# A change to a kernel

A Trainium2 kernel in raw Bass. Each change is traced through the code before it is run; then its result is given, and at the end why.

## The inputs

From the reference program:

~~~python
kernel_name = 'mk_conv_preact_d2_conv_nchw256_r2_8e9379'
~~~

The reference program's inputs, by name, type and shape:

~~~text
x: float32 [16, 128, 32, 32]
L0_conv_router_w: float32 [8, 256]
L0_conv_fused_w: float32 [1024, 16, 3, 3]
L0_conv_shared_w: float32 [128, 16, 1, 1]
L0_conv_gn_shared_g: float32 [128]
L0_conv_gn_shared_b: float32 [128]
L0_conv_expert_g: float32 [8, 128]
L0_conv_expert_b: float32 [8, 128]
L1_conv_qkv_w: float32 [384, 128]
L1_conv_qkv_b: float32 [384]
L1_conv_proj_w: float32 [128, 128]
L1_conv_proj_b: float32 [128]
L1_conv_cpb_w1: float32 [128, 2]
L1_conv_cpb_b1: float32 [128]
L1_conv_cpb_w2: float32 [8, 128]
L1_conv_dw_w: float32 [128, 1, 7, 7]
~~~

## The kernel

This version passes the check below. Parts that the changes do not touch are left out, as marked.

~~~python
from contextlib import ExitStack
import concourse.bass as bass
from concourse import mybir
F32 = mybir.dt.float32
F16 = mybir.dt.float16
BF16 = mybir.dt.bfloat16
I32 = mybir.dt.int32
U32 = mybir.dt.uint32
ALU = mybir.AluOpType
ACT = mybir.ActivationFunctionType
AX = mybir.AxisListType
B, C, H, W = 16, 128, 32, 32
PIX = H * W
HALF = PIX // 2
E = 8
TOP = 2
QD = 32
Q = C // QD
HEADS, HD = 8, 16
WS = 8
TOK = WS * WS
ROWS = H // WS
WROW = PIX // ROWS
PAIRS = (PIX // TOK) // 2
PAD = 3
HP = H + 2 * PAD
DWK = 7
TAP_RING = 3
HANK = 64
SLOT = B * HP
EPS = 1e-5
BN = float(1.0 / (1.0 + 1e-5) ** 0.5)
REL = 2 * WS - 1
GC = C // E
SH = 2 * 3 * GC
WPAD = W + 2
RUN = H * WPAD + W
WQ, WK, WV, WP, WSH = (C * n for n in range(5))
RWM = 5 * C
RWS = RWM + E
CW2 = RWS + E
EXG = CW2 + HEADS
EXB = EXG + E
VEC = EXB + E
SHG, SHB, BQ, BK, BV, BP = range(VEC, VEC + 6)
WCOLS = VEC + 6
AV4, AV16, OM = 0, C, 2 * C
PM = 2 * C + QD
CCOLS = PM + 2
ID, ID2, SEL, EYE, ONE, TBL = 0, C, 2 * C, 2 * C + 4 * C, 2 * C + 4 * C + B, 2 * C + 4 * C + B + C
TABLE = WS * REL * WS
TCOLS = TBL + TABLE
G_CONV, G_QKV, G_IMAGE = 6, 8, 16
SM_SETUP, SM_IMAGE = 4, PAIRS + 2
P_QK = 2
P_Y = 3
P_X = 5
SEMS = """
w_loaded x_loaded0 x_loaded1 x_loaded2 x_loaded3
setup_dve setup_act setup_pe setup_pool
xin_loaded xn_saved rows_loaded xn_done chosen chosen_w g_ready
y_copied bn_done aggr_done squares_done sums_done sm_ready setup_read group_read group_square group_var
rstd_done coef_scale coef_shift coefs_done silu_done sum_shared sum_first xr_done
xw_done xr_saved x1_loaded q_hi k_hi q_lo k_lo q_saved k_split k_split_hi k_saved stacked0 stacked1
v_done v_turned v_hi vt_done vt_saved vp_done s_ready s_max mx_done c_hi c_lo ct_done st_ready exp_done pv_done
recip_done o_done acc_done acc_saved
tap_zero tap_loaded0 tap_loaded1 tap_loaded2 tap_hi tap_lo tap_ready dw_ready dw_copied pe_turned acc_loaded out_done stored settled_sp settled_pool settled_dve
""".split()
def program(nc, x, wa, wx, dw, l1, cst, tmp, out):
    with ExitStack() as ctx:
        def sb(name, shape, dt=F32):
            return ctx.enter_context(nc.sbuf_tensor(name, shape, dt))
        def bank(name):
            return ctx.enter_context(nc.psum_tensor(name, [C, 512], F32))
        vt = sb("vt", [C, QD * SLOT])
        vt16 = vt[:, :].bitcast(F16).rearrange("p (i b c y) -> p i b c y", i=2, b=B, c=QD)
        pe_t = vt[:, :].rearrange("p (i b c y) -> p i b c y", i=2, b=B, c=QD)[:, :, :, :, 0:H // 2]
        vst = sb("vst", [C, 2, QD, HP], F16)
        xall = vt[:, 0:B * PIX].rearrange("p (b n) -> p b n", b=B)
        xsh = sb("xsh", [SH, TOP, H + 1, WPAD])
        y = sb("y", [C, 3, PIX])
        tc = y[:, :, :].rearrange("p k n -> p (k n)")
        xin = sb("xin", [C, PIX])
        xn = sb("xn", [C, H + 2, WPAD])
        xr = sb("xr", [C, PIX])
        x1 = sb("x1", [C, PIX])
        xw = sb("xw", [C, PIX])
        vn = sb("vn", [C, PIX])
        vtmp = sb("vtmp", [C, PIX])
        o = sb("o", [C, PIX])
        qhl = sb("qhl", [C, 2, PIX], F16)
        khl = sb("khl", [C, 2, PIX], F16)
        kpar = sb("kpar", [C, 2, 2 * PAIRS, 2, TOK], F16)
        stack = sb("stack", [C, 3 * Q * PIX // 2])
        qs = stack[:, 0:Q * PIX // 2].bitcast(F16).rearrange("p (i n) -> p i n", i=Q)
        ks = stack[:, Q * PIX // 2:].bitcast(F16).rearrange("p (i n) -> p i n", i=Q)
        TAPS = 2 * DWK * 2 * QD
        taps = stack[:, 0:TAP_RING * TAPS].rearrange("p (s n) -> p s n", s=TAP_RING)
        taps16 = stack[:, TAP_RING * TAPS:2 * TAP_RING * TAPS].bitcast(F16).rearrange("p (s t n) -> p s t n", s=TAP_RING, t=2)
        pt = sb("pt", [C, 2, 2, Q, TOK])
        vp = sb("vp", [C, 2 * PAIRS, Q, QD])
        wsel = sb("wsel", [SH, TOP, 2 * C])
        w = sb("w", [C, WCOLS])
        cc = sb("cc", [C, CCOLS])
        bias = sb("bias", [C, Q * C], F16)
        sel = sb("sel", [C, Q * C], BF16)
        ident2 = sb("ident2", [C, C], F16)
        identb = sb("identb", [C, C], BF16)
        rec = sb("rec", [C, WROW])
        gn0 = sb("gn0", [C, 2, B])
        route = sb("route", [C, B, 4])
        rnum = sb("rnum", [1, B * 4], I32)
        st = sb("st", [C, 6, 6])
        mv = sb("mv", [C, 3, 2])
        sq = sb("sq", [C, 3])
        gs = sb("gs", [C, 3, 2])
        var = sb("var", [C, 3])
        rstd = sb("rstd", [C, 3])
        power = sb("power", [C, 2, 2 * B])
        gb = sb("gb", [C, 2, 3])
        coef = sb("coef", [C, 2, 3])
        shift = sb("shift", [C, 3])
        coef2 = sb("coef2", [C, 2])
        mx = sb("mx", [C, HEADS])
        cm = sb("cm", [C, 2 * HEADS], BF16)
        ct = sb("ct", [C, C], BF16)
        btot = sb("btot", [C, 1])
        sst = sb("sst", [C, 2 * B, 6])
        smv = sb("smv", [C, B, 2])
        ssq = sb("ssq", [C, B])
        sva = sb("sva", [C, B])
        sgs = sb("sgs", [C, B, 2])
        srs = sb("srs", [C, 2 * B])
        rs = sb("rs", [B, 64])
        rb = sb("rb", [B, B, 4])
        ri = sb("ri", [B, 8], U32)
        l1s = sb("l1s", [3, C])
        hb = o[:, 0:TABLE]
        free = [y[:, n, :] for n in range(3)] + [xin[:, :], xr[:, :], x1[:, :], xw[:, :], o[:, :]]
        free += [t[:, :, :].rearrange("p t n -> p (t n)").bitcast(F32) for t in (qhl, khl)]
        free.append(pt[:, :, :, :, :].rearrange("p s w i n -> p (s w i n)"))
        free.append(xn[:, :, :].rearrange("p h w -> p (h w)")[:, 0:PIX])
        for t in (kpar[:, :, :, :, :].rearrange("p t w a m -> p (t w a m)").bitcast(F32),
                  vp[:, :, :, :].rearrange("p w i c -> p (w i c)")):
            free += [t[:, 0:PIX], t[:, PIX:2 * PIX]]
        acc = free[0:B]
        g = [bank("g0"), bank("g1")]
        sbk = [bank("s0"), bank("s1")]
        tbk = [bank("t0"), bank("t1")]
        pvb = bank("pv")
        sm = bank("sm")
        smb = sm[:, :].bitcast(BF16)
        xs = nc.dram_tensor("xs", [C, (H + 2) * WPAD], F32).ap()
        sq_d = nc.dram_tensor("sq_d", [2, C, PIX], F16).ap()
        sk_d = nc.dram_tensor("sk_d", [2, C, 2 * PIX], F16).ap()
        acc_d = nc.dram_tensor("acc_d", [B, C, PIX], F32).ap()
        sem = {n: ctx.enter_context(nc.semaphore(n)) for n in SEMS}
        tap_loaded = [sem[f"tap_loaded{n}"] for n in range(TAP_RING)]
        stacked = [sem["stacked0"], sem["stacked1"]]
        x_loaded = [sem[f"x_loaded{n}"] for n in range(4)]
        def use_base(b):
            last = isinstance(b, int) and b == B - 1
            return 2 * G_CONV + G_QKV + G_IMAGE * b - (G_CONV if last else 0)
        def conv_use(j):
            if isinstance(j, int) and j < 2:
                return (G_CONV + G_QKV) * j
            return use_base(j - 2)
        def qkv_use(j):
            if isinstance(j, int) and j == 0:
                return G_CONV
            last = isinstance(j, int) and j == B - 1
            return use_base(j - 1) + (0 if last else G_CONV)
        def proj_use(b):
            if isinstance(b, int) and b >= B - 2:
                return use_base(b) + (G_QKV if b == B - 2 else 0)
            return use_base(b) + G_CONV + G_QKV
        LAST_USE = proj_use(B - 1) + 2
        def small_slots(b):
            names = [f"max{p}" for p in range(PAIRS)]
            if not (isinstance(b, int) and b >= B - 2):
                names.insert(P_Y + 1, "gn_y")
                names.append("gn_x")
            return {n: k for k, n in enumerate(names)}
        def sm_use(b, name):
            before = SM_IMAGE * b - (2 if isinstance(b, int) and b == B - 1 else 0)
            return SM_SETUP + 5 + small_slots(b)[name] + before
        def images(eng, step):
            step(0, True, True, True)
            with eng.Fori(1, B - 3) as b:
                step(b, True, True, True)
            step(B - 3, True, True, False)
            step(B - 2, True, False, False)
            step(B - 1, False, False, False)
        block = ctx.enter_context(nc.Block())
        @block.sync
        def _(sp):
            xb = x.rearrange("b c h w -> c b (h w)")
            sp.dma_start(w[:, :], wa).then_inc(sem["w_loaded"], 16)
            sp.dma_start(cc[:, :], cst).then_inc(sem["w_loaded"], 16)
            sp.dma_start(tc[:, 0:TCOLS], tmp).then_inc(sem["w_loaded"], 16)
            sp.dma_start(l1s[:, :], l1).then_inc(sem["w_loaded"], 16)
            for n in range(4):
                sp.dma_start(xall[:, 4 * n:4 * n + 4, :], xb[:, 4 * n:4 * n + 4, :]).then_inc(x_loaded[n], 16)
            def save_qk(j):
                sp.wait_ge(sem["q_lo"], 2 * j + 2)
                sp.sem_inc(sem["settled_sp"], 1)
                if not (isinstance(j, int) and j == 0):
                    sp.wait_ge(sem["stacked1"], 96 * j)
                    sp.sem_inc(sem["settled_sp"], 1)
                sp.dma_start(sq_d.rearrange("t c n -> c t n"), qhl[:, :, :]).then_inc(sem["q_saved"], 16)
                sp.wait_ge(sem["k_split_hi"], j + 1)
                sp.sem_inc(sem["settled_sp"], 1)
                sp.wait_ge(sem["k_split"], j + 1)
                sp.sem_inc(sem["settled_sp"], 1)
                sp.dma_start(sk_d.rearrange("t c n -> c t n"),
                             kpar[:, :, :, :, :].rearrange("p t w a m -> p t (w a m)")).then_inc(sem["k_saved"], 16)
            def stack_qk(j, half):
                if half == 0:
                    sp.wait_ge(sem["q_saved"], 16 * j + 16)
                    sp.sem_inc(sem["settled_sp"], 1)
                    sp.wait_ge(sem["k_saved"], 16 * j + 16)
                    sp.sem_inc(sem["settled_sp"], 1)
                if not (isinstance(j, int) and j == 0):
                    sp.wait_ge(sem["st_ready"], PAIRS * (j - 1) + PAIRS // 2 * (half + 1))
                    sp.sem_inc(sem["settled_sp"], 1)
                n, m = HALF * half, 2 * HALF * half
                for part, t in enumerate((0, 1, 0)):
                    sp.dma_start(qs[QD * part:QD * part + QD, :, n:n + HALF],
                                 sq_d[t, :, n:n + HALF].rearrange("(i c) n -> c i n", i=Q)).then_inc(stacked[half], 16)
                for part, t in enumerate((0, 0, 1)):
                    sp.dma_start(ks[QD * part:QD * part + QD, :, m:m + 2 * HALF],
                                 sk_d[t, :, m:m + 2 * HALF].rearrange("(i c) n -> c i n", i=Q)).then_inc(stacked[half], 16)
            def image_acc(b):
                return acc_d[b] if isinstance(b, int) else acc_d[bass.ds(b, 1)].rearrange("b c n -> c (b n)")
            def save_xr(j):
                sp.wait_ge(sem["xr_done"], j + 1)
                sp.sem_inc(sem["settled_sp"], 1)
                sp.dma_start(image_acc(j), xr[:, :]).then_inc(sem["xr_saved"], 16)
            def load_x1(b):
                sp.wait_ge(sem["acc_saved"], 16 * b)
                sp.sem_inc(sem["settled_sp"], 1)
                sp.wait_ge(sem["xr_saved"], 16 * b + 16)
                sp.sem_inc(sem["settled_sp"], 1)
                sp.dma_start(x1[:, :], image_acc(b)).then_inc(sem["x1_loaded"], 16)
            def place_v(b):
                sp.wait_ge(sem["vt_done"], b + 1)
                sp.sem_inc(sem["settled_sp"], 1)
                images16 = vt[:, :].bitcast(F16).rearrange("p (i n) -> p i n", i=2)
                for part in range(2):
                    for i in range(2):
                        dst = images16[C // 2 * part:C // 2 * (part + 1), i, bass.ds(b * QD * HP, QD * HP)]
                        src = vst[C // 2 * i:C // 2 * (i + 1), part, :, :].rearrange("p c y -> p (c y)")
                        sp.dma_start(dst, src).then_inc(sem["vt_saved"], 16)
            def save_acc(b):
                sp.wait_ge(sem["acc_done"], 2 * b + 2)
                sp.sem_inc(sem["settled_sp"], 1)
                sp.dma_start(image_acc(b), x1[:, :]).then_inc(sem["acc_saved"], 16)
            def step(b, has1, has2, has3):
                place_v(b)
                load_x1(b)
                if has1:
                    save_qk(b + 1)
                    stack_qk(b + 1, 0)
                if has2:
                    save_xr(b + 2)
                if has1:
                    stack_qk(b + 1, 1)
                save_acc(b)
# ... lines 269 to 287 left out
        def _(pool):
# ... lines 289 to 315 left out
            def load_x(j):
                if not (isinstance(j, int) and j == 0):
                    pool.wait_ge(sem["sum_shared"], j)
                    pool.sem_inc(sem["settled_pool"], 1)
                src = x[j] if isinstance(j, int) else x[bass.ds(j, 1)]
                src = src.rearrange("c h w -> c (h w)") if isinstance(j, int) else src.rearrange("b c h w -> c (b h w)")
                pool.dma_start(xin[:, :], src).then_inc(sem["xin_loaded"], 16)
            def load_rows(j):
                pool.wait_ge(sem["xn_saved"], 16 * j + 16)
                pool.sem_inc(sem["settled_pool"], 1)
                for k in range(TOP):
                    e = pool.value_load(rnum[0:1, bass.ds(4 * j + 2 + k, 1)], min_val=0, max_val=E - 1)
                    size = (H + 2) * WPAD
                    for s in range(2):
                        src = bass.AP(xs.tensor, e * (GC * size) + s * WPAD, [[1, 3], [size, GC], [1, RUN]])
                        dst = xsh[SH // 2 * s:SH // 2 * (s + 1), k, :, :].rearrange("p h w -> p (h w)")[:, 0:RUN]
                        pool.dma_start(dst, src).then_inc(sem["rows_loaded"], 16)
            def rsqrt(j, n, count):
                pool.wait_ge(sem["group_var"], 2 * j + n + 1)
                nc.gpsimd.tensor_tensor(rstd[:, 0:count], var[:, 0:count], power[:, 0, 0:count],
                                        ALU.pow).then_inc(sem["rstd_done"], 1)
            def step(b, has1, has2, has3):
                pool.wait_ge(sem["v_turned"], b + 1)
                pool.sem_inc(sem["settled_pool"], 1)
# ... lines 340 to 345 left out
                nc.gpsimd.tensor_tensor(rows[:, 1], src, rows[:, 0], ALU.subtract).then_inc(sem["vt_done"], 1)
                if has2:
                    rsqrt(b + 2, 0, 3)
                if has3:
                    choose(b + 3)
                    load_x(b + 3)
                if has3:
                    load_rows(b + 3)
                if has2:
                    rsqrt(b + 2, 1, 1)
            load_x(0)
# ... lines 357 to 372 left out
        def _(act):
# ... lines 374 to 397 left out
            def copy_y(j, k):
                u = conv_use(j)
                if k == 0:
                    if isinstance(j, int) and j == 0:
                        act.wait_ge(sem["setup_dve"], 33)
                    else:
                        act.wait_ge(sem["xr_done"], j)
                for h in range(2):
                    act.wait_ge(sem["g_ready"], u + 2 * k + h + 1)
                    act.activation(y[:, k, h * HALF:(h + 1) * HALF], g[h][:, :],
                                   ACT.Identity).then_inc(sem["y_copied"], 1)
            def silu(j, k):
                act.wait_ge(sem["coefs_done"], j + 1)
                act.activation(y[:, k, :], y[:, k, :], ACT.Silu, bias=coef[:, 1, k:k + 1],
                               scale=coef[:, 0, k:k + 1]).then_inc(sem["silu_done"], 1)
            def window(j):
                act.wait_ge(sem["coef_shift"], 2 * j + 2)
                if not (isinstance(j, int) and j == 0):
                    act.wait_ge(sem["g_ready"], qkv_use(j - 1) + G_QKV)
                else:
                    act.wait_ge(sem["setup_dve"], 33)
                src = xr[:, :].rearrange("p (wy r wx c) -> p wy r wx c", wy=ROWS, r=WS, wx=ROWS)
                dst = xw[:, :].rearrange("p (wy wx r c) -> p wy r wx c", wy=ROWS, r=WS, wx=ROWS)
                for wy in range(ROWS):
                    last = act.activation(dst[:, wy], src[:, wy], ACT.Identity, bias=coef2[:, 1:2],
                                          scale=coef2[:, 0:1])
                last.then_inc(sem["xw_done"], 1)
            def high_qk(b, n):
                dst, col, used, each, hi = ((qhl, BQ, "q_saved", 16, "q_hi"), (khl, BK, "k_split", 1, "k_hi"))[n]
                act.wait_ge(sem[used], each * b)
                for h in range(2):
                    act.wait_ge(sem["g_ready"], qkv_use(b) + 2 * n + h + 1)
                    act.activation(dst[:, 0, h * HALF:(h + 1) * HALF], g[h][:, :], ACT.Identity,
                                   bias=w[:, col:col + 1]).then_inc(sem[hi], 1)
            def part_k(b):
                act.wait_ge(sem["k_hi"], 2 * b + 2)
                act.wait_ge(sem["k_saved"], 16 * b)
                for par in range(2):
                    last = act.activation(kpar[:, 0, :, par, :], khl[:, 0, :].rearrange("p (w m) -> p w m", m=TOK),
                                          ACT.Identity, scale=cc[:, PM + par:PM + par + 1])
                last.then_inc(sem["k_split_hi"], 1)
# ... lines 439 to 453 left out
            def exponential(b, p):
                s = PAIRS * b + p
                act.wait_ge(sem["st_ready"], s + 1)
                act.wait_ge(sem["pv_done"], PAIRS * b + max(p - 1, 0))
                act.activation(pt[:, p % 2].rearrange("p w i n -> p (w i n)"), tbk[p % 2][:, :],
                               ACT.Exp).then_inc(sem["exp_done"], 1)
            def step(b, has1, has2, has3):
                if has2:
                    copy_y(b + 2, 0)
                for p in range(PAIRS):
                    if has2 and p == P_Y + 1:
                        for k in range(3):
                            silu(b + 2, k)
# ... lines 467 to 473 left out
                    if has1 and p == 0:
                        window(b + 1)
                    if has2 and p < TOP:
                        copy_y(b + 2, p + 1)
                if has1:
# ... lines 479 to 497 left out
            def pe_out(c):
                act.wait_ge(sem["dw_ready"], c + 1)
                act.activation(pe_t[:, :, :, c, :], (sbk + tbk)[c % 4][:, :].rearrange("p (b h y) -> p h b y", h=2, b=B),
                               ACT.Identity).then_inc(sem["dw_copied"], 1)
# ... lines 502 to 513 left out
        def _(dve):
            v = nc.vector
            step_no = [0]
            def link(ins):
                step_no[0] += 1
                ins.then_inc(sem["setup_dve"], 1)
                dve.wait_ge(sem["setup_dve"], step_no[0])
# ... lines 521 to 531 left out
            link(v.tensor_tensor(ssq[:, :], smv[:, :, 0], smv[:, :, 0], ALU.mult))
            link(v.tensor_tensor(sgs[:, :, 1], smv[:, :, 1], ssq[:, :], ALU.add))
            v.tensor_scalar(ssq[:, :], smv[:, :, 1], PIX / (PIX - 1.0), None, ALU.mult)
            link(v.tensor_copy(sgs[:, :, 0], smv[:, :, 0]))
            dve.wait_ge(sem["sm_ready"], 1)
            v.tensor_copy(sgs[:, :, :].rearrange("p b t -> p (b t)"), sm[:, 0:2 * B]).then_inc(sem["setup_read"], 1)
            dve.wait_ge(sem["setup_read"], 1)
            v.tensor_tensor(sva[:, :], sgs[:, :, 0], sgs[:, :, 0], ALU.mult).then_inc(sem["group_square"], 1)
            dve.wait_ge(sem["group_square"], 1)
            link(v.scalar_tensor_tensor(out=sva[:, :], in0=sgs[:, :, 1], scalar=EPS, in1=sva[:, :],
                                        op0=ALU.add, op1=ALU.subtract))
            dve.wait_ge(sem["setup_pool"], 2)
            v.tensor_copy(gn0[:, 0, :], srs[:, 0:B])
            link(v.scalar_tensor_tensor(out=gn0[:, 1, :], in0=sgs[:, :, 0], scalar=-1.0, in1=srs[:, 0:B],
                                        op0=ALU.mult, op1=ALU.mult))
            link(v.tensor_tensor(sva[:, :], smv[:, :, 0], sgs[:, :, 0], ALU.subtract))
            v.tensor_tensor(smv[:, :, 0], sva[:, :], srs[:, 0:B], ALU.mult)
            link(v.tensor_tensor(smv[:, :, 1], srs[:, B:2 * B], srs[:, 0:B], ALU.mult))
            dve.wait_ge(sem["sm_ready"], 2)
            v.tensor_copy(rs[:, 0:8], sm[0:B, 0:E]).then_inc(sem["setup_read"], 1)
            dve.wait_ge(sem["setup_read"], 2)
            link(v.tensor_copy(rs[:, 40:48], rs[:, 0:8]))
            for n in range(2):
                if n:
                    link(v.tensor_scalar(rs[:, 0:8], rs[:, 24:32], 30.0, -30.0, ALU.min, ALU.max))
                link(v.tensor_reduce(rs[:, 18:19], rs[:, 0:8], AX.X, ALU.max))
                link(v.tensor_scalar(rs[:, 16:17], rs[:, 18:19], -1.0, None, ALU.mult))
                dve.wait_ge(sem["setup_act"], 3 + n)
                link(v.reciprocal(rs[:, 19:20], rs[:, 17:18]))
                link(v.tensor_scalar(rs[:, 24:32], rs[:, 8:16], rs[:, 19:20], None, ALU.mult))
            link(v.max(rs[:, 32:40], rs[:, 24:32]))
            link(v.max_index(ri[:, :], rs[:, 32:40], rs[:, 24:32]))
            link(v.tensor_tensor(rs[:, 20:21], rs[:, 32:33], rs[:, 33:34], ALU.add))
            link(v.tensor_scalar(rs[:, 21:22], rs[:, 20:21], 1e-6, None, ALU.add))
            link(v.reciprocal(rs[:, 22:23], rs[:, 21:22]))
            v.tensor_scalar(rs[:, 48:50], rs[:, 32:34], rs[:, 22:23], None, ALU.mult)
            link(v.tensor_copy(rs[:, 50:52], ri[:, 0:2]))
            for b in range(B):
                last = v.tensor_scalar(rb[:, b, :], rs[:, 48:52], tc[0:B, EYE + b:EYE + b + 1], None, ALU.mult)
            link(last)
            dve.wait_ge(sem["sm_ready"], 3)
            v.tensor_copy(route[:, :, :].rearrange("p b t -> p (b t)"), sm[:, 0:4 * B]).then_inc(sem["setup_read"], 1)
            dve.wait_ge(sem["setup_read"], 3)
            link(v.tensor_copy(identb[:, :], tc[:, ID:ID + C]))
            link(v.tensor_scalar(w[:, WQ:WQ + C], w[:, WQ:WQ + C], HD ** -0.5, None, ALU.mult))
            link(v.tensor_copy(rnum[:, :], route[0:1, :, :].rearrange("p b t -> p (b t)")))
            dve.wait_ge(sem["setup_act"], 2)
            src = xw[:, 0:512].rearrange("p (m h) -> p h m", h=HEADS)
            dst = bias[:, :].rearrange("p (h m) -> p h m", h=HEADS)
            link(v.tensor_scalar(dst, src, 16.0, None, ALU.mult))
            link(v.scalar_tensor_tensor(out=dst[TOK:C], in0=src[TOK:C], scalar=16.0, in1=dst[TOK:C],
                                        op0=ALU.mult, op1=ALU.subtract))
            dve.wait_ge(sem["sm_ready"], 4)
            v.tensor_tensor(btot[:, :], sm[:, 0:1], w[:, BP:BP + 1], ALU.add).then_inc(sem["setup_read"], 1)
            dve.wait_ge(sem["setup_read"], 4)
            link(v.tensor_scalar(w[:, BQ:BQ + 1], w[:, BQ:BQ + 1], HD ** -0.5, None, ALU.mult))
            def group_sums(j, n, count):
                v.tensor_tensor(sq[:, 0:count], mv[:, 0:count, 0], mv[:, 0:count, 0],
                                ALU.mult).then_inc(sem["squares_done"], 1)
                dve.wait_ge(sem["squares_done"], 2 * j + n + 1)
                v.tensor_tensor(mv[:, 0:count, 1], mv[:, 0:count, 1], sq[:, 0:count],
                                ALU.add).then_inc(sem["sums_done"], 1)
            def group_variance(j, n, count, use):
                dve.wait_ge(sem["sm_ready"], use)
                v.tensor_copy(gs[:, 0:count, :].rearrange("p k t -> p (k t)"),
                              sm[:, 0:2 * count]).then_inc(sem["group_read"], 1)
                dve.wait_ge(sem["group_read"], 2 * j + n + 1)
                v.tensor_tensor(sq[:, 0:count], gs[:, 0:count, 0], gs[:, 0:count, 0],
                                ALU.mult).then_inc(sem["group_square"], 1)
                dve.wait_ge(sem["group_square"], 2 * j + n + 2)
                v.scalar_tensor_tensor(out=var[:, 0:count], in0=gs[:, 0:count, 1], scalar=EPS,
                                       in1=sq[:, 0:count], op0=ALU.add,
                                       op1=ALU.subtract).then_inc(sem["group_var"], 1)
            def y_stats(j, k):
                for h in range(2):
                    dve.wait_ge(sem["y_copied"], 6 * j + 2 * k + h + 1)
                    last = v.bn_stats(st[:, 2 * k + h, :], y[:, k, h * HALF:(h + 1) * HALF])
                if k == 2:
                    last.then_inc(sem["bn_done"], 1)
                    dve.wait_ge(sem["bn_done"], 2 * j + 1)
                    dve.sem_inc(sem["settled_dve"], 1)
                    for k in range(3):
                        last = v.bn_aggr(mv[:, k, :], st[:, 2 * k:2 * k + 2, :].rearrange("p a s -> p (a s)"))
                    last.then_inc(sem["aggr_done"], 1)
                    dve.wait_ge(sem["aggr_done"], 2 * j + 1)
                    group_sums(j, 0, 3)
            def y_coefs(j):
                dve.wait_ge(sem["rstd_done"], 2 * j + 1)
                dve.wait_ge(sem["chosen"], j + 1)
                if not (isinstance(j, int) and j == 0):
                    dve.wait_ge(sem["silu_done"], 3 * j)
                v.tensor_tensor(coef[:, 0, :], rstd[:, :], gb[:, 0, :], ALU.mult).then_inc(sem["coef_scale"], 1)
                dve.wait_ge(sem["coef_scale"], 2 * j + 1)
                v.tensor_tensor(shift[:, :], gs[:, :, 0], coef[:, 0, :], ALU.mult).then_inc(sem["coef_shift"], 1)
                dve.wait_ge(sem["coef_shift"], 2 * j + 1)
                v.tensor_tensor(coef[:, 1, :], gb[:, 1, :], shift[:, :], ALU.subtract).then_inc(sem["coefs_done"], 1)
            def residual(j, part):
                wk = [(route[:, j, k:k + 1] if isinstance(j, int)
                       else route[:, :, :].rearrange("p b t -> p (b t)")[:, bass.ds(4 * j + k, 1)]) for k in range(TOP)]
                if part == 0:
                    dve.wait_ge(sem["silu_done"], 3 * j + 1)
                    if not (isinstance(j, int) and j == 0):
                        dve.wait_ge(sem["xr_saved"], 16 * j)
                        dve.wait_ge(sem["xw_done"], j)
                    v.tensor_tensor(xr[:, :], y[:, 0, :], xin[:, :], ALU.add).then_inc(sem["sum_shared"], 1)
                    return
                if part == 1:
                    dve.wait_ge(sem["silu_done"], 3 * j + 2)
                    dve.wait_ge(sem["sum_shared"], j + 1)
                    v.scalar_tensor_tensor(out=xr[:, :], in0=y[:, 1, :], scalar=wk[0], in1=xr[:, :],
                                           op0=ALU.mult, op1=ALU.add).then_inc(sem["sum_first"], 1)
                    return
                dve.wait_ge(sem["silu_done"], 3 * j + 3)
                dve.wait_ge(sem["sum_first"], j + 1)
                v.scalar_tensor_tensor(out=xr[:, :], in0=y[:, 2, :], scalar=wk[1], in1=xr[:, :],
                                       op0=ALU.mult, op1=ALU.add).then_inc(sem["xr_done"], 1)
                dve.wait_ge(sem["xr_done"], j + 1)
                for h in range(2):
                    last = v.bn_stats(st[:, h, :], xr[:, h * HALF:(h + 1) * HALF])
                last.then_inc(sem["bn_done"], 1)
                dve.wait_ge(sem["bn_done"], 2 * j + 2)
                dve.sem_inc(sem["settled_dve"], 1)
                v.bn_aggr(mv[:, 0, :], st[:, 0:2, :].rearrange("p a s -> p (a s)")).then_inc(sem["aggr_done"], 1)
                dve.wait_ge(sem["aggr_done"], 2 * j + 2)
                group_sums(j, 1, 1)
            def x_coefs(j):
                dve.wait_ge(sem["rstd_done"], 2 * j + 2)
                v.tensor_copy(coef2[:, 0:1], rstd[:, 0:1]).then_inc(sem["coef_scale"], 1)
                v.scalar_tensor_tensor(out=coef2[:, 1:2], in0=gs[:, 0, 0:1], scalar=-1.0, in1=rstd[:, 0:1],
                                       op0=ALU.mult, op1=ALU.mult).then_inc(sem["coef_shift"], 1)
            def maxima(b, p):
                s = PAIRS * b + p
                dve.wait_ge(sem["s_ready"], s + 1)
                v.tensor_reduce(mx[:, :], sbk[p % 2][:, :].rearrange("p (h m) -> p h m", h=HEADS), AX.X,
                                ALU.max).then_inc(sem["s_max"], 1)
                dve.wait_ge(sem["s_max"], s + 1)
                v.tensor_copy(cm[:, 0:HEADS], mx[:, :]).then_inc(sem["c_hi"], 1)
                dve.wait_ge(sem["c_hi"], s + 1)
                v.tensor_tensor(cm[:, HEADS:2 * HEADS], mx[:, :], cm[:, 0:HEADS], ALU.subtract).then_inc(sem["c_lo"], 1)
            def outputs(b, r):
                n = ROWS * b + r
                dve.wait_ge(sem["pv_done"], PAIRS * b + 2 * r + 2)
                v.reciprocal(rec[:, :], pvb[:, WROW:2 * WROW]).then_inc(sem["recip_done"], 1)
                dve.wait_ge(sem["recip_done"], n + 1)
                if r == 0 and not (isinstance(b, int) and b == 0):
                    dve.wait_ge(sem["acc_done"], 2 * b)
                v.tensor_tensor(o[:, r * WROW:(r + 1) * WROW].rearrange("p (r x c) -> p x r c", r=WS, x=ROWS),
                                pvb[:, 0:WROW].rearrange("p (x r c) -> p x r c", r=WS, x=ROWS),
                                rec[:, :].rearrange("p (x r c) -> p x r c", r=WS, x=ROWS),
                                ALU.mult).then_inc(sem["o_done"], 1)
            def low_qk(b, n):
                dst, col, hi, lo = ((qhl, BQ, "q_hi", "q_lo"), (khl, BK, "k_hi", "k_lo"))[n]
                for h in range(2):
                    part = slice(h * HALF, (h + 1) * HALF)
                    dve.wait_ge(sem[hi], 2 * b + h + 1)
                    v.scalar_tensor_tensor(out=dst[:, 1, part], in0=g[h][:, :], scalar=w[:, col:col + 1],
                                           in1=dst[:, 0, part], op0=ALU.add, op1=ALU.subtract
                                           ).then_inc(sem[lo], 1)
            def part_k(b):
                dve.wait_ge(sem["k_lo"], 2 * b + 2)
                dve.wait_ge(sem["k_saved"], 16 * b)
                for par in range(2):
                    last = v.tensor_scalar(kpar[:, 1, :, par, :], khl[:, 1, :].rearrange("p (w m) -> p w m", m=TOK),
                                           cc[:, PM + par:PM + par + 1], None, ALU.mult)
                last.then_inc(sem["k_split"], 1)
            def turn_v(b):
                dve.wait_ge(sem["v_done"], 2 * b + 2)
                dve.wait_ge(sem["vt_done"], b)
                v.transpose(vtmp[:, :].rearrange("p (c y) -> p y c", c=QD),
                            vn[:, :].rearrange("p (y x) -> p y x", x=W)[:, :, ::-1]).then_inc(sem["v_turned"], 1)
            def step(b, has1, has2, has3):
                for p in range(PAIRS):
                    s = PAIRS * b + p
                    dve.wait_ge(sem["sm_ready"], sm_use(b, f"max{p}"))
                    dve.wait_ge(sem["st_ready"], s)
                    v.tensor_copy(ct[0:2 * HEADS, :], smb[0:2 * HEADS, 0:C]).then_inc(sem["ct_done"], 1)
                    if p < PAIRS - 1:
                        maxima(b, p + 1)
                    if p % 2 == 0 and p:
                        outputs(b, p // 2 - 1)
                    if has2 and p == P_Y:
                        group_variance(b + 2, 0, 3, sm_use(b, "gn_y"))
                    if has1 and p in (P_QK, P_QK + 1):
                        low_qk(b + 1, p - P_QK)
                    if has2 and p == P_Y:
                        y_coefs(b + 2)
                    if has2 and p <= TOP:
                        y_stats(b + 2, p)
                    if has1 and p == P_QK + 2:
                        part_k(b + 1)
                    if has2 and p >= P_X:
                        residual(b + 2, p - P_X)
                if has1:
                    maxima(b + 1, 0)
                outputs(b, ROWS - 1)
                if has2:
                    group_variance(b + 2, 1, 1, sm_use(b, "gn_x"))
                u = proj_use(b)
                for h in range(2):
                    dve.wait_ge(sem["g_ready"], u + h + 1)
                    dve.wait_ge(sem["x1_loaded"], 16 * b + 16)
                    part = slice(h * HALF, (h + 1) * HALF)
                    v.scalar_tensor_tensor(out=x1[:, part], in0=g[h][:, :], scalar=btot[:, 0:1], in1=x1[:, part],
                                           op0=ALU.add, op1=ALU.add).then_inc(sem["acc_done"], 1)
                if has1:
                    turn_v(b + 1)
                if has2:
                    x_coefs(b + 2)
            for k in range(3):
                y_stats(0, k)
            group_variance(0, 0, 3, SM_SETUP + 1)
            y_coefs(0)
            residual(0, 0)
            residual(0, 1)
            residual(0, 2)
            group_variance(0, 1, 1, SM_SETUP + 2)
            x_coefs(0)
            low_qk(0, 0)
            low_qk(0, 1)
            part_k(0)
            turn_v(0)
            for k in range(3):
                y_stats(1, k)
            group_variance(1, 0, 3, SM_SETUP + 3)
            y_coefs(1)
            residual(1, 0)
            residual(1, 1)
            residual(1, 2)
            group_variance(1, 1, 1, SM_SETUP + 4)
            x_coefs(1)
            maxima(0, 0)
            images(dve, step)
            for c in range(QD):
                r = c % TAP_RING
                dve.wait_ge(sem["tap_hi"], c + 1)
                v.tensor_tensor(taps16[0:C // 2, r, 1, :], taps[0:C // 2, r, :], taps16[0:C // 2, r, 0, :],
                                ALU.subtract).then_inc(sem["tap_lo"], 1)
                dve.wait_ge(sem["tap_lo"], c + 1)
                v.tensor_copy(taps16[C // 2:C, r, :, :].rearrange("p t n -> p (t n)"),
                              taps16[0:C // 2, r, :, :].rearrange("p t n -> p (t n)")).then_inc(sem["tap_ready"], 1)
            def turn_back(b):
                dve.wait_ge(sem["dw_copied"], QD)
                if b >= 2:
                    dve.wait_ge(sem["g_ready"], LAST_USE + 2 * (b - 1))
                dst = (vn, vtmp)[b % 2][:, :].rearrange("p (i y x) -> p i y x", i=2, x=W)
                for half in range(2):
                    last = v.transpose(dst[:, half], pe_t[:, half, b].rearrange("p c y -> p y c"))
                last.then_inc(sem["pe_turned"], 1)
            turn_back(0)
            dve.wait_ge(sem["acc_loaded"], 16 * B)
            for b in range(B):
                if b + 1 < B:
                    turn_back(b + 1)
                for h in range(2):
                    dve.wait_ge(sem["g_ready"], LAST_USE + 2 * b + h + 1)
                    part = slice(h * HALF, (h + 1) * HALF)
                    v.tensor_tensor(acc[b][:, part], g[h][:, :], acc[b][:, part], ALU.add).then_inc(sem["out_done"], 1)
        @block.tensor
        def _(pe):
            mm = nc.tensor.matmul
            pe.wait_ge(sem["w_loaded"], 64)
            for n, bk in enumerate((tbk[0], sbk[0])):
                at = TBL + n * TABLE // 2
                last = mm(bk[:, 0:TABLE // 2], l1s[:, :], tc[0:3, at:at + TABLE // 2], start=True, stop=True)
            last.then_inc(sem["setup_pe"], 1)
            pe.wait_ge(sem["setup_act"], 1)
            for m in range(TOK):
                at = (WS - 1 - m % WS) * REL * WS + (WS - 1 - m // WS) * WS
                for part in range(2):
                    last = mm(tbk[1][TOK * part:TOK * part + TOK, HEADS * m:HEADS * m + HEADS],
                              hb[:, at:at + TOK], w[:, CW2:CW2 + HEADS], start=True, stop=True)
            last.then_inc(sem["setup_pe"], 1)
            pe.wait_ge(sem["setup_dve"], 7)
            mm(sm[:, 0:2 * B], cc[:, AV4:AV4 + C], sgs[:, :, :].rearrange("p b t -> p (b t)"), start=True,
               stop=True).then_inc(sem["sm_ready"], 1)
            pe.wait_ge(sem["setup_dve"], 11)
            mm(sm[0:B, 0:E], smv[:, :, 0], w[:, RWM:RWM + E], start=True, stop=False)
            mm(sm[0:B, 0:E], smv[:, :, 1], w[:, RWS:RWS + E], start=False, stop=True).then_inc(sem["sm_ready"], 1)
            pe.wait_ge(sem["setup_dve"], 28)
            mm(sm[:, 0:4 * B], tc[0:B, ONE:ONE + C], rb[:, :, :].rearrange("p b t -> p (b t)"), start=True,
               stop=True).then_inc(sem["sm_ready"], 1)
            pe.wait_ge(sem["setup_read"], 3)
            mm(sm[:, 0:1], w[:, WP:WP + C], w[:, BV:BV + 1], start=True, stop=True).then_inc(sem["sm_ready"], 1)
            pe.wait_ge(sem["setup_dve"], 34)
            def convolve(j, k):
                first = isinstance(j, int) and j == 0
                if k == 0:
                    pe.wait_ge(sem["xn_done"], j + 1)
                    for h in range(2):
                        if isinstance(j, int) and j == 1:
                            pe.wait_ge(sem["vp_done"], 2 * h + 2)
                        elif isinstance(j, int) and j == 2:
                            pe.wait_ge(sem["y_copied"], G_CONV + 2 * TOP + h + 1)
                        elif not first:
                            pe.wait_ge(sem["acc_done"], 2 * (j - 3) + h + 1)
                        mm(g[h][:, :], w[:, WSH:WSH + C], xn[:, 1 + 16 * h:17 + 16 * h, 1:W + 1], start=True,
                           stop=True).then_inc(sem["g_ready"], 1)
                    return
                if k == 1:
                    pe.wait_ge(sem["rows_loaded"], 32 * TOP * (j + 1))
                    pe.wait_ge(sem["chosen_w"], 16 * TOP * (j + 1))
                for h in range(2):
                    pe.wait_ge(sem["y_copied"], 6 * j + 2 * (k - 1) + h + 1)
                    for dy in range(2):
                        last = mm(g[h][:, :], wsel[:, k - 1, C * dy:C * dy + C],
                                  xsh[:, k - 1, dy + 16 * h:dy + 16 * h + 16, 0:W], start=(dy == 0), stop=(dy == 1))
                    last.then_inc(sem["g_ready"], 1)
            def average(j, n, count, col, maxima=0):
                pe.wait_ge(sem["sums_done"], 2 * j + n + 1)
                if n or not (isinstance(j, int) and j == 0):
                    pe.wait_ge(sem["group_read"], 2 * j + n)
                pe.wait_ge(sem["ct_done"], maxima)
                mm(sm[:, 0:2 * count], cc[:, col:col + C], mv[:, 0:count, :].rearrange("p k t -> p (k t)"),
                   start=True, stop=True).then_inc(sem["sm_ready"], 1)
            def project_qk(b, n):
                if n == 0:
                    pe.wait_ge(sem["xw_done"], b + 1)
                    if isinstance(b, int) and b == B - 1:
                        pe.wait_ge(sem["acc_done"], 2 * (b - 2) + 2)
                    elif isinstance(b, int) and b == 0:
                        pe.wait_ge(sem["y_copied"], G_CONV)
                    else:
                        pe.wait_ge(sem["y_copied"], G_CONV * b + 2 * G_CONV)
                for h in range(2):
                    if n:
                        pe.wait_ge(sem["q_lo"], 2 * b + h + 1)
                    mm(g[h][:, :], w[:, (WQ, WK)[n]:(WQ, WK)[n] + C], xw[:, h * HALF:(h + 1) * HALF], start=True,
                       stop=True).then_inc(sem["g_ready"], 1)
            def project_v(b):
                nat = xw[:, :].rearrange("p (wy wx r c) -> p wy r wx c", wy=ROWS, r=WS, wx=ROWS)
                for h in range(2):
                    pe.wait_ge(sem["k_lo"], 2 * b + h + 1)
                    for k in range(2):
                        last = mm(g[h][:, k * WROW:(k + 1) * WROW], w[:, WV:WV + C], nat[:, 2 * h + k],
                                  start=True, stop=True)
                    last.then_inc(sem["g_ready"], 1)
            def project_vt(b):
                wv = w[:, WV:WV + C].rearrange("p (i t c) -> p t i c", i=Q, t=2)
                for h in range(2):
                    pe.wait_ge(sem["v_done"], 2 * b + h + 1)
                    for n in range(PAIRS):
                        win = PAIRS * h + n
                        for par in range(2):
                            last = mm(g[h][TOK * par:TOK * par + TOK, n * TOK:n * TOK + TOK],
                                      xw[:, win * TOK:win * TOK + TOK], wv[:, par], start=True, stop=True)
                    last.then_inc(sem["g_ready"], 1)
            def scores(b, p):
                s = PAIRS * b + p
                if p == 0:
                    pe.wait_ge(sem["stacked0"], 96 * b + 96)
                if p == PAIRS // 2:
                    pe.wait_ge(sem["stacked1"], 96 * b + 96)
                pe.wait_ge(sem["s_max"], PAIRS * b + max(p - 1, 0))
                bk = sbk[p % 2]
                mm(bk[:, :], ident2[:, :], bias[:, :], start=True, stop=False, skip_group_check=True)
                for i in range(Q):
                    for n in range(2):
                        at = (2 * p + n) * TOK
                        last = mm(bk[TOK * n:TOK * n + TOK, C * i:C * i + C], qs[0:3 * QD, i, at:at + TOK],
                                  ks[0:3 * QD, i, 2 * at:2 * at + C], start=False, stop=(i == Q - 1), skip_group_check=True)
                last.then_inc(sem["s_ready"], 1)
            def turned_scores(b, p):
                s = PAIRS * b + p
                pe.wait_ge(sem["exp_done"], PAIRS * b + max(p - 1, 0))
                bk = tbk[p % 2][:, :].rearrange("p (w i n) -> p i w n", w=2, i=Q)
                for i in range(Q):
                    mm(bk[:, i], bias[:, C * i:C * i + C], ident2[:, :], start=(i == 0), stop=False,
                       skip_group_check=True)
                for i in range(Q):
                    for n in range(2):
                        at = (2 * p + n) * TOK
                        mm(bk[:, i, n], ks[0:3 * QD, i, 2 * at:2 * at + C], qs[0:3 * QD, i, at:at + TOK],
                           start=False, stop=False, skip_group_check=True)
                pe.wait_ge(sem["ct_done"], s + 1)
                for i in range(Q):
                    last = mm(bk[:, i], sel[:, C * i:C * i + C], ct[:, :], start=False, stop=(i == Q - 1),
                              skip_group_check=True)
                last.then_inc(sem["st_ready"], 1)
            def values(b, p):
                s = PAIRS * b + p
                pe.wait_ge(sem["exp_done"], s + 1)
# ... lines 913 to 924 left out
                last.then_inc(sem["pv_done"], 1)
            def turn_maxima(b, p, has2):
                pe.wait_ge(sem["c_lo"], PAIRS * b + p + 1)
                pe.wait_ge(sem["ct_done"], PAIRS * b + p)
                pe.wait_ge(sem["group_read"], min(2 * b + 4, 2 * B) if isinstance(b, int) and not has2
                           else 2 * b + 4 + (p > P_Y))
                nc.tensor.transpose(smb[0:2 * HEADS, 0:C], cm[:, :], identb[:, :]).then_inc(sem["sm_ready"], 1)
            def step(b, has1, has2, has3):
                if has2:
                    convolve(b + 2, 0)
                for p in range(PAIRS):
                    if p + 1 < PAIRS:
                        scores(b, p + 1)
                    turn_maxima(b, p, has2)
                    if p:
                        values(b, p - 1)
                    turned_scores(b, p)
                    if has2 and p == P_Y:
                        average(b + 2, 0, 3, AV16, PAIRS * b + p + 1)
                    if has2 and p < TOP:
                        convolve(b + 2, p + 1)
                    if has1 and p in (P_QK, P_QK + 1):
# ... lines 947 to 950 left out
                values(b, PAIRS - 1)
                if has2:
                    average(b + 2, 1, 1, AV4, PAIRS * (b + 1))
                if has1:
# ... lines 955 to 1045 left out
def kernel(**inputs):
# ... lines 1047 to 1052 left out
    args = {k: nc.dram_tensor(k, v.shape, mybir.dt.from_np(v.dtype), kind="ExternalInput").ap()
            for k, v in arrays.items()}
    out = nc.dram_tensor("out", (B, C, H, W), F32, kind="ExternalOutput").ap()
# ... lines 1056 to 1059 left out
~~~

## The check

Each version is built for the chip and then run in the instruction-level simulator with its race detector on. The run must end, and the outputs must be finite and agree with the reference within bounds. A version can fail by a data race, a semaphore race, a deadlock, NaN or inf, wrong values, a read of memory that it has not written, or a refusal by the build. The simulator fills memory that was never written with NaN and refuses most reads of bytes that still belong to an earlier tile.

## Change 1, to the kernel above

~~~diff
--- before.py
+++ after.py
@@ -54,7 +54,7 @@
 SM_SETUP, SM_IMAGE = 4, PAIRS + 2
 P_QK = 2
 P_Y = 3
-P_X = 5
+P_X = 4
 SEMS = """
 w_loaded x_loaded0 x_loaded1 x_loaded2 x_loaded3
 setup_dve setup_act setup_pe setup_pool
~~~

### Trace

1. The diff has one hunk. `P_X = 5` becomes `P_X = 4`. In the printed lines it is read only in the DVE `step`: `if has2 and p >= P_X:` / `residual(b + 2, p - P_X)`. Through `residual` it touches `xr`, `st`, `mv`, `sq`, the DRAM tensor `acc_d` by way of the saved `xr`, and the semaphores `sum_shared`, `sum_first`, `xr_done`, `bn_done`, `aggr_done`, `squares_done`, `sums_done`.

2. Trip counts. `PIX` = 1024 and `TOK` = 64, so `PAIRS` = 16 // 2 = 8 and p runs 0 to 7. Before, p = 5, 6, 7 gave parts 0, 1, 2. Now p = 4, 5, 6, 7 give parts 0, 1, 2, 3. The condition has no upper bound.

3. Does the earlier start of part 0 stall? In step b = 0, j = 2, part 0 at p = 4 waits `silu_done` 7, `xr_saved` 32 and `xw_done` 2. ACT issues the three `silu(b + 2, k)` at its own p = 4, and these wait `coefs_done` 3, which DVE supplies by `y_coefs(b + 2)` at p = 3. `window(1)` runs on ACT at p = 0 and brings `xw_done` to 2. `xr_saved` 32 needs the saves of images 0 and 1; for a middle trip `save_xr(b + 1)` sits in the previous SP step, while the one for image 1 lies in SP lines left out. No printed line makes these depend on DVE work after p = 4, so no cycle appears there.

4. What does part 3 do? `residual` tests `if part == 0` and `if part == 1`, each with a return; anything else falls through to the body of part 2. Part 3 is therefore a second execution of that body: `out=xr[:, :], in0=y[:, 2, :], scalar=wk[1], in1=xr[:, :]`, then bn_stats, bn_aggr and `group_sums(j, 1, 1)`.

5. Values for j = 2 at p = 6 (part 2). The two earlier images leave `xr_done` at 2, `bn_done` at 4, `aggr_done` at 4 and `sums_done` at 4; `y_stats` for j = 2 raises the last three to 5. Part 2 then brings `xr_done` to 3 and the others to 6.

6. At p = 7, part 3 waits `silu_done` 9 and `sum_first` 3, both already met, and writes `xr`. Is this write ordered behind the readers of `xr`? SP has `save_xr(2)`: `sp.wait_ge(sem["xr_done"], j + 1)`, that is 3, followed by `sp.dma_start(image_acc(j), xr[:, :])`. The first part 2 releases that DMA once SP reaches it, and its completion is `xr_saved` = 48. Only part 0 waits on `xr_saved`; part 3 does not. The p = 7 lines in between wait `sm_ready` and `st_ready`, which do not speak for that DMA. The write and the DMA's read are unordered.

7. Inside part 3 there is a second case. After the new write comes `dve.wait_ge(sem["xr_done"], j + 1)`, again 3, already met by part 2, although this write will make it 4. `v.bn_stats(st[:, h, :], xr[...])` thus reads `xr` straight behind its writer with no effective wait. The Trainium skill's VectorE page says that the drain between DVE instructions does not make a same-engine read after write safe. The same happens at `bn_done` 6 before `bn_aggr`, at `aggr_done` 6 before `group_sums`, and at `squares_done` 6 before the add into `mv`.

8. Other engines. PE's `average(b + 2, 1, 1, ...)` waits `sums_done` 2·2 + 1 + 1 = 6, met by the first pass, while part 3 rewrites `mv[:, 0, :]`; another unordered pair. For j = 3, `average` with n = 0 waits `sums_done` 7, which the surplus increment already supplies. A last trip with has2, b = 13 and j = 15, repeats the fault with larger surpluses.

9. Values and waits. If the run continued, image 2 would hold `wk[1] * y2` twice in `xr`, which makes its statistics and output wrong. The extra increments only raise counters that are waited with `wait_ge`, so they release waits early and do not hang them. They come from one engine, DVE, in its own order, so the primary fault is the memory access and not rival increments.

10. Weighing: the ineffective `xr_done` wait in step 7 holds on every schedule, and the `xr` write against the save DMA comes in the same part. Both are met at j = 2, before any output is compared. Wrong values rank behind, a semaphore race is a smaller possibility, and a hang is unlikely. The forecast is a data race on `xr`.

Verdict before the run: it fails with a data race (chance of passing: 2 in 100).

### Result

The version failed with a data race.

~~~text
RaceCondition: Single-core race (core 0)
WRITE(xr) without proper synchronization with prior op READ(xr) that updates xr_saved to 48, but this WRITE only waited on xr_saved >= 32. The prior op is SDMA packets on HWDGE queue of SP (qSPDynamicHW) engines 0,1,2,3,4,5,6,7,8,9,10,11,12,13,14,15 (#37 on engine 0).
Prior Instruction I-125 :  SP DMACopy out=[dt.float32@acc_d_set+262144:[[1024, 128], [1, 1024]]] in=[dt.float32@xr_set:[[1024, 128], [1, 1024]]] queue=qSPDynamicHW mode=Copy oob_is_err=True cce_op=AluOpType.bypass single_packet=False ant_dge_precooked=True  update:S[xr_saved]+=16
Current Instruction I-2271 : DVE TensorScalarPtr wait:S[sum_first]>=3 out=[dt.float32@xr_set:[[1024, 128], [1, 1024]]] in=[dt.float32@y_set+2048:[[3072, 128], [1, 1024]], dt.float32@route_set+9:[[64, 128], [1, 1]], dt.float32@xr_set:[[1024, 128], [1, 1024]]] op0=AluOpType.mult reverse0=False op1=AluOpType.add reverse1=False apply_transpose=False is_tensor_scalar_addr=False is_scalar_tensor_tensor=True is_tensor_tensor_scan=False negate_second_output=False  update:S[xr_done]++1
~~~

## Trying a fix

Step 6 found it: at `p` = 7 the surplus part 3 writes `xr` with only `sum_first` 3 waited, while the save DMA raises `xr_saved` to 48 and DVE knows 32. The condition needs an upper bound, so three parts run at 4, 5 and 6; added waits would leave image 2 wrong.

~~~diff
--- before.py
+++ after.py
@@ -720,5 +720,5 @@
                     if has1 and p == P_QK + 2:
                         part_k(b + 1)
-                    if has2 and p >= P_X:
+                    if has2 and P_X <= p < P_X + 3:
                         residual(b + 2, p - P_X)
                 if has1:
~~~

Each image again gets one pass of parts 0, 1 and 2, so `xr_done`, `bn_done`, `aggr_done` and `sums_done` return to their counts. The new risk is part 0 at `p` = 4 waiting for `silu_done`, `xw_done` and `xr_saved`. The coefficients come from DVE at `p` = 3, the window and the previous save come earlier, so no cycle is expected. Lines left out of the ACT step are the small remaining doubt. Chance of passing: 94 in 100.

The patched version passed the check.

The run confirms that one pass of three parts per image passes the check with `P_X = 4` kept, and that the earlier start ends without a deadlock; the patched version was not run on a chip. The patch cures the fault and gives up nothing. One word of the cause is false: "only `sum_first` 3 waited", since part 3 also has `dve.wait_ge(sem["silu_done"], 3 * j + 3)`, already met. That image 1's save comes earlier rests on left-out lines.

## Why change 1 failed

The rule, from the message, is that a write must be ordered behind the earlier read's completion. Before the change, `P_X = 5` made p = 7 part 2, so the open condition never reached a fourth call, and the next `xr` write was part 0 of the next image, behind its `xr_saved` wait.

A chip could be harmed by the race: the Trainium skill's architecture page calls unsynchronised concurrent access to one memory a real hazard (not run).

The trace in hindsight. The forecast was right. Step 4 decided it: part 3 is "a second execution of that body". Step 6 then gave the reported pair, with part 0's wait from step 3.

Step 10 listed the weak `xr_done` wait of step 7 first; the run stopped at the `xr` write of step 6. The reads of step 7, the `mv` pair of step 8 and the doubled sum of step 9 were never reported by a run; the patched version has none of them, since part 3 is gone. Step 3 leaned on left-out SP lines for image 1's save; that the patched version keeps `P_X = 4` and ends settles its doubt about a stall.

To carry over. When a constant that starts a staged sequence inside a loop is moved earlier, count the calls at the loop's end: an open condition such as `p >= P_X` can add a stage, and a function whose last branch is the fall-through runs it again with waits already met.
